# A change to a kernel

A Trainium2 kernel in raw Bass. Each change is traced through the code before it is run; then its result is given, and at the end why.

## The inputs

The reference program's inputs, by name, type and shape:

~~~text
x: float32 [8, 128, 512]
ctx_4096: float32 [8, 128, 512]
mask_BxSxS2_bk0: bool [8, 128, 128]
L0_attn_up_w: float32 [128, 512]
L0_attn_gate_w: float32 [128, 512]
L0_attn_local_point: float32 [128]
L0_attn_local_approx_output: float32 [512, 128]
L0_attn_fuse_weight: float32 [512, 128, 6]
L0_attn_discount_factor: float32 [6]
L0_attn_ffn_gate_w: float32 [1248, 512]
L0_attn_ffn_up_w: float32 [1248, 512]
L0_attn_ffn_down_w: float32 [512, 1248]
L0_xattn_position_bias: float32 [32, 128, 128]
L0_xattn_ln_weight: float32 [512]
L0_xattn_w_q: float32 [4096, 512]
L0_xattn_w_k: float32 [4096, 512]
L0_xattn_w_v: float32 [4096, 512]
L0_xattn_w_out: float32 [512, 4096]
L0_ffn_Wg: float32 [1376, 512]
L0_ffn_Wu: float32 [1376, 512]
L0_ffn_Wd: float32 [512, 1376]
L0_ffn_ag: float32 [1376]
L0_ffn_au: float32 [1376]
L0_ffn_ad: float32 [512]
~~~

## The kernel

This version passes the check below. Parts that the changes do not touch are left out, as marked.

~~~python
from contextlib import ExitStack
import concourse.bass as bass
from concourse import mybir
P = 128
F32 = mybir.dt.float32
F32R = mybir.dt.float32r
BF16 = mybir.dt.bfloat16
U8 = mybir.dt.uint8
U32 = mybir.dt.uint32
I32 = mybir.dt.int32
ALU = mybir.AluOpType
ACT = mybir.ActivationFunctionType
AX_X = mybir.AxisListType.X
BATCH, SEQ, D = 8, 128, 512
HALVES = 2
HB = BATCH // HALVES
N = HB * SEQ
C = D // P
TT = N // P
HEADS = 32
GH = 4
GROUPS = HEADS // GH
ORDERS = 6
POLY = ORDERS + 1
KEEP_ORDER = 4
THD = 2.5
F1 = -(-1248 // P)
F3 = -(-1376 // P)
LN_EPS = 1e-5
RMS_EPS = 1e-5
MASKED = 2.0 ** 100
A1, T1 = 1 + F1, POLY + F1
A30, T30 = HALVES * A1, HALVES * T1
POLY_STEPS = 3 + ORDERS
LAST_T = T30 + HALVES * F3 - 1
HN = HALVES * HEADS
PART_END = {0: T1 - 1, 1: T30 - 1, 4: T30 + F3 - 1, 5: LAST_T}
FEW = P // HB
LEAD_K, LEAD_T = 6, 5
RING = 2 * GH
FEATURES_1, FEATURES_2 = HEADS - LEAD_T - 2, HN - 2
COL_POINT, COL_LNW, COL_DISC = 0, 1, 1 + C
COL_AG = COL_DISC + ORDERS
COL_AU = COL_AG + F3
COLS = COL_AU + F3
PEEL1, PEEL3 = 3, 4
LOOP1, LOOP3 = (F1 - 1 - PEEL1) // 2, (F3 - 1 - PEEL3) // 2
SCANS = (GROUPS - 2) * GH
SCAN = F3 * 3 * D // SCANS
assert SCAN * SCANS == F3 * 3 * D and SCAN <= 2 * N
LOW_BITS = 0xFFF
def decoder_kernel(nc, xT, ctxT, ctxF, x_tok, mask, consts, ad, a1, b1, ax, wqn, wvh, bx, bias, w3, out):
    with ExitStack() as ctx:
        def sb(name, shape, dt=F32):
            return ctx.enter_context(nc.sbuf_tensor(name, shape, dt))
        def two(name, shape, dt=F32):
            return [sb(f"{name}{i}", shape, dt) for i in range(2)]
        def sem(name):
            return ctx.enter_context(nc.semaphore(name))
        a_raw, a_hi, a_lo = two("a_raw", [P, 2 * C * P]), two("a_hi", [P, 2, C, P], F32R), two("a_lo", [P, 2, C, P], F32R)
        b_raw, b_hi, b_lo = two("b_raw", [P, D]), two("b_hi", [P, D], F32R), two("b_lo", [P, D], F32R)
        with ExitStack() as early:
            def first(name, shape, dt=F32):
                return early.enter_context(nc.sbuf_tensor(name, shape, dt))
            stage = first("stage", [P, C * N])
            feat_hi, feat_lo = [None, None], [None, None]
            for h in range(HALVES):
                feat_hi[h], feat_lo[h] = first(f"feat_hi{h}", [P, C, N], F32R), first(f"feat_lo{h}", [P, C, N], F32R)
        wq, wv = two("wq", [P, D]), two("wv", [P, D])
        k_ring = sb("k_ring", [P, RING, N])
        t_ring = two("t_ring", [P, C, HB, FEW, GH])
        ctx_raw, few_ctx = two("ctx_raw", [P, C * N]), two("few_ctx", [P, C * P])
        xn = two("xn", [P, C, N])
        ak, wo = two("ak", [P, 2 * C * P]), two("wo", [P, D])
# ... lines 75 to 85 left out
        score = [sb(f"score{i}", [P, HB, P]) for i in range(GH)]
        prob = two("prob", [P, HB, P])
        prob_t = two("prob_t", [P, N])
        bias_sb = two("bias_sb", [P, GH * P])
# ... lines 90 to 97 left out
        resid = sb("resid", [P, HALVES * TT, D])
        normed = sb("normed", [P, TT, D])
        ad_sb = sb("ad_sb", [P, D])
        const = sb("const", [P, COLS])
        stats = sb("stats", [P, TT, 6])
        moments = sb("moments", [P, TT, 2])
        scale, rms_scale = sb("scale", [P, TT]), sb("rms_scale", [P, TT])
        neg_mean = sb("neg_mean", [P, TT])
        exponent = sb("exponent", [P, TT])
        ident = sb("ident", [P, P])
        table_in, table_out = sb("table_in", [P, 1]), sb("table_out", [P, 1])
        bank = [ctx.enter_context(nc.psum_tensor(f"bank{i}", [P, 512], F32)) for i in range(4)]
        acc = [ctx.enter_context(nc.psum_tensor(f"acc{t}", [P, D], F32)) for t in range(TT)]
        a_dma, b_dma = [sem("a_dma0"), sem("a_dma1")], [sem("b_dma0"), sem("b_dma1")]
        gate_dma = sem("gate_dma")
        chunk_dma = [sem(f"chunk_dma{c}") for c in range(C)]
        stage_dma = sem("stage_dma")
        ak_dma, wq_dma = [sem("ak_dma0"), sem("ak_dma1")], [sem("wq_dma0"), sem("wq_dma1")]
        wv_dma, wo_dma = [sem("wv_dma0"), sem("wv_dma1")], [sem("wo_dma0"), sem("wo_dma1")]
        bias_dma = [sem("bias_dma0"), sem("bias_dma1")]
# ... lines 118 to 123 left out
        a_used = sem("a_used")
# ... lines 125 to 128 left out
        acc_full = sem("acc_full")
        silu_ok, hidden_ok = sem("silu_ok"), sem("hidden_ok")
        poly_ok, ratio_in, ratio_ok = sem("poly_ok"), sem("ratio_in"), sem("ratio_ok")
        k_ok, t_ok, v_ok, u_ok = sem("k_ok"), sem("t_ok"), sem("v_ok"), sem("u_ok")
        added_ok, neg_max_ok, exp_ok = sem("added_ok"), sem("neg_max_ok"), sem("exp_ok")
        shifted_ok, sum_ok = sem("shifted_ok"), sem("sum_ok")
        inv_ok, prob_ok, turned_ok = sem("inv_ok"), sem("prob_ok"), sem("turned_ok")
        xn_ok = sem("xn_ok")
        mask_ok, key_scale_ok = sem("mask_ok"), sem("key_scale_ok")
        few_dma, ctx_dma = sem("few_dma"), sem("ctx_dma")
        many_ok, keys_flag_ok = sem("many_ok"), sem("keys_flag_ok")
        normed_ok, root_step = sem("normed_ok"), sem("root_step")
        acc_read, acc_sum, moments_ok, scale_ok = sem("acc_read"), sem("acc_sum"), sem("moments_ok"), sem("scale_ok")
        ln_step, operand_ok, part_ok = sem("ln_step"), sem("operand_ok"), sem("part_ok")
        piece_dma = [sem("piece_dma0"), sem("piece_dma1")]
        piece_free, piece_bits, top_ok, all_ok, flag_ok = sem("piece_free"), sem("piece_bits"), sem("top_ok"), sem("all_ok"), sem("flag_ok")
        last_stats = sem("last_stats")
        last_moments, last_scale = sem("last_moments"), sem("last_scale")
        last_sum, last_offset, last_act_ok = sem("last_sum"), sem("last_offset"), sem("last_act_ok")
        last_ok, last_out_dma = sem("last_ok"), sem("last_out_dma")
        table_in_ok = sem("table_in_ok")
        ident_set, ident_ok = sem("ident_set"), sem("ident_ok")
        block = ctx.enter_context(nc.Block())
        def staged(k):
            return C + k
        @block.sync
        def _(sp):
            def load_a(n, par, src):
                if not isinstance(n, int) or n >= 2:
                    sp.wait_ge(a_lo_ok, n)
                sp.dma_start(a_raw[par][:], src).then_inc(a_dma[par], 16)
            def load_b(m, par, src):
                if not isinstance(m, int) or m >= 2:
                    sp.wait_ge(b_lo_ok, m - 1)
                sp.dma_start(b_raw[par][:], src).then_inc(b_dma[par], 16)
            def load_bias(g):
                if g >= 2:
                    sp.wait_ge(score_mm, (g - 1) * GH)
                sp.dma_start(bias_sb[g % 2][:], bias[g % GROUPS]).then_inc(bias_dma[g % 2], 16)
            def load_qk(n):
                if n >= 2:
                    sp.wait_ge(t_mm, n - 1)
                sp.dma_start(ak[n % 2][:], ax[n % HEADS]).then_inc(ak_dma[n % 2], 16)
                sp.dma_start(wq[n % 2][:], wqn[n % HEADS]).then_inc(wq_dma[n % 2], 16)
            def load_v(n):
                if n >= 2:
                    sp.wait_ge(v_mm, n - 1)
                sp.dma_start(wv[n % 2][:], wvh[n % HEADS]).then_inc(wv_dma[n % 2], 16)
            def load_o(n):
                if n >= 2:
                    sp.wait_ge(out_used, n - 1)
                sp.dma_start(wo[n % 2][:], bx[n % HEADS]).then_inc(wo_dma[n % 2], 16)
            sp.dma_start(a_raw[0][:, 0:C * P], a1[0][:, 0:C * P]).then_inc(gate_dma, 16)
            for c in range(1, C):
                sp.dma_start(stage[:, c * N:(c + 1) * N], xT[0][:, c * N:(c + 1) * N]).then_inc(chunk_dma[c], 16)
            sp.dma_start(a_raw[0][:, C * P:], a1[0][:, C * P:]).then_inc(a_dma[0], 16)
            for h in range(HALVES):
                a0, t0 = h * A1, h * T1
                def load_step1(f, static_f):
                    load_a(f + (a0 + 1), (a0 + 1 + static_f) % 2, a1[f + 1])
                    load_b(f + (t0 + POLY), (t0 + POLY + static_f) % 2, b1[f + POLY])
                if h > 0:
                    load_a(a0, a0 % 2, a1[0])
                load_b(t0, t0 % 2, b1[0])
                load_a(a0 + 1, (a0 + 1) % 2, a1[1])
                load_b(t0 + 1, (t0 + 1) % 2, b1[1])
                load_a(a0 + 2, a0 % 2, a1[2])
                for m in range(2, POLY + 1):
                    load_b(t0 + m, (t0 + m) % 2, b1[m])
                load_b(t0 + POLY + 1, (t0 + POLY + 1) % 2, b1[POLY + 1])
                load_step1(2, 2)
                with sp.Fori(0, LOOP1) as i:
                    for j in range(2):
                        load_step1(i * 2 + (PEEL1 + j), PEEL1 + j)
                load_step1(F1 - 1, F1 - 1)
            sp.wait_ge(stage_lo_ok, staged(1))
            for n in range(2):
                load_qk(n)
# ... lines 207 to 211 left out
            def load_piece(k, par):
                sp.wait_ge(piece_free, k + 1)
                sp.dma_start(pair0[:, 0:SCAN] if par == 0 else pair1[:, 0:SCAN],
                             pieces[:, bass.ds(k * SCAN, SCAN)]).then_inc(piece_dma[par], 16)
# ... lines 216 to 228 left out
                def load_step3(f, static_f):
                    if h > 0 or static_f > 0:
                        load_a(f + a0, (a0 + static_f) % 2, w3[f][:, 0:2 * D])
                    load_b(f + t0, (t0 + static_f) % 2, w3[f][:, 2 * D:])
# ... lines 233 to 237 left out
                load_step3(F3 - 1, F3 - 1)
            for t in range(TT - 1):
                sp.wait_ge(last_act_ok, t + 1)
                sp.dma_start(out[1, t], resid[:, TT + t, :]).then_inc(last_out_dma, 16)
            sp.wait_ge(last_ok, 1)
            sp.dma_start(out[1, TT - 1][:P // 2], resid[:P // 2, 2 * TT - 1, :]).then_inc(last_out_dma, 16)
            sp.wait_ge(last_out_dma, (TT + 1) * 16)
        @block.gpsimd
        def _(pool):
            pool.memset(ident[:], 0.0).then_inc(ident_set, 1)
            pool.wait_ge(ident_set, 1)
            pool.memset(exponent[:], -0.5)
            pool.affine_select(out=ident[:], in_=ident[:], compare_op=ALU.not_equal, fill=1.0, base=0,
                               pattern=[[-1, P]], channel_multiplier=1).then_inc(ident_ok, 1)
            pool.dma_start(const[:], consts).then_inc(const_dma, 16)
            pool.dma_start(mask_words[:], mask).then_inc(mask_dma, 16)
            pool.dma_start(ad_sb[:], ad).then_inc(mask_dma, 16)
            def load_stage(k, src):
                pool.wait_ge(stage_lo_ok, k + staged(-1))
                pool.dma_start(stage[:], src).then_inc(stage_dma, 16)
            variance = moments[:, :, 1]
            roots = [0]
            def inverse_root(out_ap, src, epsilon):
                pool.tensor_scalar(out_ap, src, epsilon, None, ALU.add).then_inc(root_step, 1)
                roots[0] += 1
                pool.wait_ge(root_step, roots[0])
                return pool.tensor_tensor(out_ap, out_ap, exponent[:, 0:out_ap.shape[1]], ALU.pow)
# ... lines 265 to 278 left out
            def normalise(p):
                scales(p)
                pool.wait_ge(scale_ok, p + 1)
                for t in range(TT):
                    x = resid[:, (p % 2) * TT + t, :]
                    ins = pool.tensor_scalar(x, x, moments[:, t, 0:1], scale[:, t:t + 1], ALU.subtract, ALU.mult)
                    ins.then_inc(normed_ok if p < 2 else operand_ok if p < 4 else part_ok, 1)
                if p < 2:
                    for t in range(TT):
                        pool.wait_ge(normed_ok, p * TT + t + 1)
                        pool.tensor_scalar(normed[:, t, :], resid[:, (p % 2) * TT + t, :], rms_scale[:, t:t + 1], None,
                                           ALU.mult).then_inc(operand_ok, 1)
            load_stage(1, xT[1])
            for h in range(HALVES):
                pool.dma_start(resid[:, h * TT:(h + 1) * TT, :], x_tok[h]).then_inc(resid_dma, 16)
            pool.wait_ge(stage_lo_ok, staged(1))
            for h in range(HALVES):
                pool.dma_start(few_ctx[h][:], ctxF[h]).then_inc(few_dma, 16)
            for h in range(HALVES):
                pool.dma_start(ctx_raw[h][:], ctxT[h]).then_inc(ctx_dma, 16)
            pool.wait_ge(many_ok, 2)
            pool.partition_all_reduce(many[:, BATCH + 1:BATCH + 2], many[:, BATCH:BATCH + 1], P,
# ... lines 301 to 311 left out
            def add_scaled(p, t):
                pool.wait_ge(acc_read, p * TT + t + 1)
                x = resid[:, (p % 2) * TT + t, :]
                pool.tensor_tensor(x, normed[:, t, :], x, ALU.add).then_inc(acc_sum, 1)
# ... lines 316 to 329 left out
        def _(pe):
            def passes(out_ap, w_hi, w_lo, x_hi, x_lo, start, stop):
                products = [(w_hi, x_hi)] + [(w_hi, x_lo)] * (x_lo is not None) + [(w_lo, x_hi)] * (w_lo is not None)
                for k, (w, x) in enumerate(products):
                    mm = pe.matmul(out_ap, w, x, start=start and k == 0, stop=stop and k == len(products) - 1,
                                   skip_group_check=True)
                return mm
            def project(bank_, par, which, half, x_hi=feat_hi, x_lo=feat_lo, low=True):
                for c in range(C):
                    mm = passes(bank_[:], a_hi[par][:, which, c, :], a_lo[par][:, which, c, :] if low else None,
                                x_hi[half][:, c, :], x_lo[half][:, c, :], c == 0, c == C - 1)
                return mm
            def down(m, par, part, first=False, last=False, low=True, tiles=range(TT)):
                pe.wait_ge(b_lo_ok, m + 1)
                pe.wait_ge(tile_lo_ok, m + 1)
                for t in tiles:
                    if first and part > 0:
                        pe.wait_ge(acc_read, (part - 1) * TT + t + 1)
                    rows = slice(t * P, (t + 1) * P)
                    mm = passes(acc[t][:], tile_hi[par][:, rows], tile_lo[par][:, rows], b_hi[par][:],
                                b_lo[par][:] if low else None,
                                first, last)
                    if last and t < TT - 1:
                        mm.then_inc(acc_full, 1)
                if tiles[-1] == TT - 1:
                    mm.then_inc(b_used, 1)
            def transposes(p, c, bank_, src):
                pe.wait_ge(operand_ok, (p + 1) * TT)
                for t in range(TT):
                    mm = pe.transpose(bank_[:, t * P:(t + 1) * P], src[:, t, c * P:(c + 1) * P], ident[:])
                mm.then_inc(feat_mm, 1)
            def gate(a, par, half, done, low=True):
                pe.wait_ge(a_lo_ok, a + 2)
                pe.wait_ge(silu_ok, done)
                project(bank[0], par, 0, half, low=low).then_inc(first_mm, 1)
            def up(par, half, done, low=True):
                pe.wait_ge(hidden_ok, done)
                project(bank[1], par, 1, half, low=low).then_inc(a_used, 1)
            pe.wait_ge(ident_ok, 1)
            for h in range(HALVES):
                a0, t0, s0 = h * A1, h * T1, h * F1
                def step1(f, sf):
                    gate(f + (a0 + 1), (a0 + 1 + sf) % 2, h, f + s0)
                    up((a0 + 1 + sf) % 2, h, f + s0)
                    down(f + (t0 + POLY - 1), (t0 + POLY - 1 + sf) % 2, h)
                if h == 0:
                    pe.wait_ge(a_lo_ok, 1)
                    for c in range(C):
# ... lines 378 to 382 left out
                else:
# ... lines 384 to 387 left out
                    pe.wait_ge(hidden_ok, s0)
                project(bank[1], a0 % 2, 1, h).then_inc(a_used, 1)
                if h > 0:
                    down(t0 - 1, (t0 - 1) % 2, h - 1, last=True)
# ... lines 392 to 395 left out
                pe.wait_ge(tile_lo_ok, t0 + 1)
                project(bank[1], (a0 + 1) % 2, 1, h).then_inc(a_used, 1)
                for m in range(POLY):
                    down(t0 + m, (t0 + m) % 2, h, first=(m == 0))
                for f in range(1, PEEL1):
                    step1(f, f)
                with pe.Fori(0, LOOP1) as i:
                    for j in range(2):
                        step1(i * 2 + (PEEL1 + j), PEEL1 + j)
                if h == 0:
                    step1(F1 - 1, F1 - 1)
            f, a, h = F1 - 1, 2 * A1 - 1, 1
            transposes(0, 0, bank[2], normed)
            gate(a, a % 2, h, s0 + f)
            transposes(0, 1, bank[3], normed)
            up(a % 2, h, s0 + f)
            pe.wait_ge(xn_ok, 1)
            transposes(0, 2, bank[2], normed)
            down(T30 - 2, (T30 - 2) % 2, h)
            pe.wait_ge(xn_ok, 2)
            transposes(0, 3, bank[3], normed)
            def attention(few):
# ... lines 418 to 441 left out
                    for c in range(C):
                        if few:
                            mm = pe.matmul(bank[0][:, c * P:(c + 1) * P], wq[par][:, c * P:(c + 1) * P], k_ring[:, n % RING, 0:P],
                                           start=True, stop=True)
                        else:
                            mm = pe.matmul(bank[0][:], ak[par][:, c * P:(c + 1) * P], xn[half][:, c, :],
                                           start=(c == 0), stop=(c == C - 1))
                    mm.then_inc(t_mm, 1)
                def add_bias(n, g, j):
                    pe.wait_ge(bias_dma[g % 2], 16 * (g // 2 + 1))
                    rows = bias_sb[g % 2][:].rearrange("p (h k) -> p h k", h=GH)
                    if few:
                        rows = rows[:, :, SEQ - FEW:].rearrange("p h k -> p k h").unsqueeze(1).broadcast_to([P, HB, FEW, GH])
                        pe.matmul(bank[2][:].rearrange("p (b k h) -> p b k h", b=HB, h=GH), ident[:], rows, start=True, stop=False,
                                  skip_group_check=True)
                    else:
                        rows = rows[:, j, :].unsqueeze(1).broadcast_to([P, HB, SEQ])
                        pe.matmul(bank[2][:].rearrange("p (b k) -> p b k", b=HB), ident[:], rows, start=True, stop=False,
                                  skip_group_check=True)
                def group_scores(g, part):
                    half = g // GROUPS
                    if part == 0:
                        if g > 0:
                            pe.wait_ge(added_ok, g * GH)
                        pe.wait_ge(t_ok, (g + 1) * GH)
                        pe.wait_ge(xn_ok, (half + 1) * C)
                        add_bias(g * GH, g, 0)
                    for b in range(2 * part, 2 * part + 2):
                        for c in range(C):
                            mm = pe.matmul(bank[2][:, b * P:(b + 1) * P], xn[half][:, c, b * SEQ:(b + 1) * SEQ],
                                           t_ring[g % 2][:, c, b, :, :].rearrange("p k h -> p (k h)"), start=False, stop=(c == C - 1),
                                           skip_group_check=True)
                    if part == 1:
                        mm.then_inc(score_mm, GH)
                def head_scores(n):
                    g, j = n // GH, n % GH
                    if n > 0:
                        pe.wait_ge(added_ok, n)
                    pe.wait_ge(t_ok, n + 1)
                    pe.wait_ge(k_ok, n + 1)
                    add_bias(n, g, j)
                    for b in range(HB):
                        mm = pe.matmul(bank[2][:, b * P:(b + 1) * P], t_ring[g % 2][:, b, :, :, j].rearrange("p b k -> p (b k)"),
                                       k_ring[:, n % RING, b * SEQ:(b + 1) * SEQ], start=False, stop=True, skip_group_check=True)
                    mm.then_inc(score_mm, 1)
                def turn(n):
                    pe.wait_ge(prob_ok, n + 1)
                    pe.wait_ge(v_ok, n + 1)
                    if few:
                        j = n % GH
                        mm = pe.transpose(bank[3][:, 0:P], prob[n % 2][:].rearrange("p b k -> p (b k)")[:, j:N:GH], ident[:])
                    else:
                        for b in range(HB):
                            mm = pe.transpose(bank[3][:, b * P:(b + 1) * P], prob[n % 2][:, b, :], ident[:])
                    mm.then_inc(turned_mm, 1)
                def values(n):
                    half, par = n // HEADS, n % 2
                    pe.wait_ge(wv_dma[par], 16 * (n // 2 + 1))
                    if n == 0:
                        pe.wait_ge(xn_ok, C)
                    else:
                        pe.wait_ge(turned_ok, n)
                    if few:
                        for c in range(C):
                            mm = pe.matmul(bank[3][:, 0:P], wv[par][:, c * P:(c + 1) * P], few_ctx[half][:, c * P:(c + 1) * P],
                                           start=(c == 0), stop=(c == C - 1))
                    else:
                        for b in range(HB):
                            for c in range(C):
                                mm = pe.matmul(bank[3][:, b * P:(b + 1) * P], ctx_raw[half][:, c * N + b * SEQ:c * N + (b + 1) * SEQ],
                                               wv[par][:, c * P:(c + 1) * P], start=(c == 0), stop=(c == C - 1))
                    mm.then_inc(v_mm, 1)
# ... lines 514 to 526 left out
                def weigh(n):
# ... lines 528 to 545 left out
                    mm.then_inc(out_used, 1)
                def features(p, c, src, done):
                    if c % 2 == 0:
                        pe.wait_ge(t_ok, done)
                    if p < 2:
                        pe.wait_ge(xn_ok, p * C + c)
                    else:
                        pe.wait_ge(feat_lo_ok, (p - 2) * C + c)
                    transposes(p, c, bank[0], src)
# ... lines 555 to 604 left out
            def last_block(low):
                def step3(f, sf, h, first=False):
                    a, t, done = f + (A30 + h * F3), f + (T30 + h * F3 - 1), f + (HALVES * F1 + h * F3)
                    gate(a, (A30 + h * F3 + sf) % 2, h, done, low=low)
                    up((A30 + h * F3 + sf) % 2, h, done, low=low)
                    down(t, (T30 + h * F3 - 1 + sf) % 2, 4 + h, first=first, low=low)
# ... lines 611 to 652 left out
        def _(act):
            act.dma_start(stage[:, 0:N], xT[0][:, 0:N]).then_inc(chunk_dma[0], 16)
            act.wait_ge(table_in_ok, 1)
            act.activation(table_out[:], table_in[:], ACT.Exp)
            def split_a(n, par):
                act.wait_ge(a_dma[par], n * 8 + (16 - 8 * par))
                if not isinstance(n, int) or n >= 2:
                    act.wait_ge(a_used, n - 1)
                act.activation(a_hi[par][:].rearrange("p w c k -> p (w c k)"), a_raw[par][:], ACT.Copy).then_inc(a_hi_ok, 1)
            def split_b(m, par):
                act.wait_ge(b_dma[par], m * 8 + (16 - 8 * par))
                if not isinstance(m, int) or m >= 2:
                    act.wait_ge(b_used, m - 1)
                act.activation(b_hi[par][:], b_raw[par][:], ACT.Copy).then_inc(b_hi_ok, 1)
            def split_stage(k, hi):
                act.wait_ge(stage_dma, k * 16)
                act.activation(hi[:].rearrange("p c n -> p (c n)"), stage[:], ACT.Copy).then_inc(stage_hi_ok, 1)
            def tile_from(m, par, src):
                if not isinstance(m, int) or m >= 2:
                    act.wait_ge(b_used, m - 1)
                act.activation(tile_hi[par][:], src, ACT.Copy).then_inc(tile_hi_ok, 1)
            def silu(a, done, last_block, f):
                act.wait_ge(first_mm, a + 1)
                act.wait_ge(hidden_ok, done)
                if last_block:
                    act.activation(gated[:], bank[0][:], ACT.Silu, scale=const[:, bass.ds(f + COL_AG, 1)]).then_inc(silu_ok, 1)
                else:
                    act.activation(gated[:], bank[0][:], ACT.Silu).then_inc(silu_ok, 1)
            def feed(a, apar, m, mpar, done, last_block=False, f=0, split_next=True, between=None):
                silu(a, done, last_block, f)
                if split_next:
                    split_a(a + 1, 1 - apar)
                if between is not None:
                    between()
                split_b(m, mpar)
                act.wait_ge(hidden_ok, done + 1)
                tile_from(m, mpar, hidden[mpar])
            def chunk(p, c, bank_):
                act.wait_ge(feat_mm, p * C + c + 1)
                if p < 2:
                    act.activation(xn[p][:, c, :], bank_[:], ACT.Copy,
                                   scale=const[:, COL_LNW + c:COL_LNW + c + 1]).then_inc(xn_ok, 1)
                else:
                    act.activation(feat_hi[p % 2][:, c, :], bank_[:], ACT.Copy).then_inc(feat_hi_ok, 1)
            def split_half_a(which):
                act.activation(a_hi[0][:, which].rearrange("p c k -> p (c k)"), a_raw[0][:, which * C * P:(which + 1) * C * P],
                               ACT.Copy).then_inc(a_hi_ok, 1)
            act.wait_ge(gate_dma, 16)
            split_half_a(0)
            for c in range(C):
                act.wait_ge(chunk_dma[c], 16)
                act.activation(feat_hi[0][:, c, :], stage[:, c * N:(c + 1) * N], ACT.Copy).then_inc(stage_hi_ok, 1)
            act.wait_ge(a_dma[0], 16)
            split_half_a(1)
            act.wait_ge(const_dma, 16)
            act.wait_ge(ratio_in, 1)
            act.activation(ratio[:], ratio_log[:], ACT.Exp).then_inc(ratio_ok, 1)
            for h in range(HALVES):
                a0, t0, s0 = h * A1, h * T1, h * F1
                def step1(f, sf, between=None):
                    feed(f + (a0 + 1), (a0 + 1 + sf) % 2, f + (t0 + POLY), (t0 + POLY + sf) % 2, f + s0, between=between)
                split_a(a0 + 1, (a0 + 1) % 2)
                if h == 0:
                    act.activation(table_out[:], table_in[:], ACT.Silu)
                act.wait_ge(a_used, a0 + 1)
                tile_from(t0, t0 % 2, bank[1][:])
                split_b(t0, t0 % 2)
                for m in range(1, POLY):
                    split_b(t0 + m, (t0 + m) % 2)
                    act.wait_ge(poly_ok, h * POLY_STEPS + 3 + m)
                    tile_from(t0 + m, (t0 + m) % 2, hidden[(t0 + m) % 2])
                    if m == 1:
                        silu(a0 + 1, s0, False, 0)
# ... lines 726 to 737 left out
            chunk(0, 0, bank[2])
            silu(a, done, False, 0)
            chunk(0, 1, bank[3])
            split_a(a + 1, (a + 1) % 2)
            chunk(0, 2, bank[2])
            split_b(m, m % 2)
            act.wait_ge(hidden_ok, done + 1)
            tile_from(m, m % 2, hidden[m % 2])
            chunk(0, 3, bank[3])
            def copy_keys(n):
                act.wait_ge(k_mm, n + 1)
                if n >= RING:
                    act.wait_ge(score_mm, n - RING + 1)
                act.activation(k_ring[:, n % RING, :], bank[1][:], ACT.Copy).then_inc(k_ok, 1)
            def copy_queries(n):
                act.wait_ge(t_mm, n + 1)
                if n >= RING:
                    act.wait_ge(score_mm, n - RING + 1)
                act.activation(t_ring[n // GH % 2][:].rearrange("p c b k h -> p (c b k h)")[:, n % GH:GH * N:GH], bank[0][:],
                               ACT.Copy).then_inc(t_ok, 1)
            def copy_turned(n):
                act.wait_ge(turned_mm, n + 1)
                if n >= 2:
                    act.wait_ge(out_used, n - 1)
                act.activation(prob_t[n % 2][:], bank[3][:], ACT.Copy).then_inc(turned_ok, 1)
            def exponentials(n):
                act.wait_ge(shifted_ok, n + 1)
                if n >= 2:
                    act.wait_ge(turned_mm, n - 1)
                act.activation(prob[n % 2][:], score[n % GH][:], ACT.Exp).then_inc(exp_ok, 1)
            def copy_values(n):
                act.wait_ge(v_mm, n + 1)
                if n >= 2:
                    act.wait_ge(u_mm, n - 1)
                act.activation(v_sb[n % 2][:], bank[3][:], ACT.Copy).then_inc(v_ok, 1)
            def copy_outer(n):
                act.wait_ge(u_mm, n + 1)
                if n >= 2:
                    act.wait_ge(out_used, n - 1)
                act.activation(u_sb[n % 2][:], bank[1][:], ACT.Copy).then_inc(u_ok, 1)
            for n in range(-LEAD_K, HN):
                if 0 <= n + LEAD_T < HN:
# ... lines 780 to 799 left out
            def step3(f, sf, h, split_next=True):
                feed(f + (A30 + h * F3), (A30 + h * F3 + sf) % 2, f + (T30 + h * F3), (T30 + h * F3 + sf) % 2,
                     f + (s0 + h * F3), last_block=True, f=f, split_next=split_next)
# ... lines 803 to 834 left out
            for t in range(TT - 1):
                act.wait_ge(last_offset, t + 1)
                x = resid[:, TT + t, :]
                act.activation(x, x, ACT.Identity, scale=scale[:, t:t + 1], bias=neg_mean[:, t:t + 1]).then_inc(last_act_ok, 1)
            act.wait_ge(last_ok, 1)
            act.dma_start(out[1, TT - 1][P // 2:], resid[P // 2:, 2 * TT - 1, :]).then_inc(last_out_dma, 16)
        @block.vector
        def _(dve):
            def low(out_ap, whole, high):
                return dve.tensor_tensor(out_ap, whole, high, ALU.subtract)
            def split_a(n, par):
                dve.wait_ge(a_hi_ok, n + 2)
                low(a_lo[par][:].rearrange("p w c k -> p (w c k)"), a_raw[par][:],
                    a_hi[par][:].rearrange("p w c k -> p (w c k)").bitcast(F32)).then_inc(a_lo_ok, 1)
            def split_b(m, par):
                dve.wait_ge(b_hi_ok, m + 1)
                low(b_lo[par][:], b_raw[par][:], b_hi[par][:].bitcast(F32)).then_inc(b_lo_ok, 1)
            def split_stage(k, hi, lo):
                dve.wait_ge(stage_hi_ok, k + C)
                low(lo[:].rearrange("p c n -> p (c n)"), stage[:],
                    hi[:].rearrange("p c n -> p (c n)").bitcast(F32)).then_inc(stage_lo_ok, 1)
            def tile_rest(m, par, src):
                dve.wait_ge(tile_hi_ok, m + 1)
                low(tile_lo[par][:], src, tile_hi[par][:].bitcast(F32)).then_inc(tile_lo_ok, 1)
            def product(a, done, m, mpar, last_block, f):
                dve.wait_ge(silu_ok, done + 1)
                dve.wait_ge(a_used, a + 1)
                dve.wait_ge(tile_lo_ok, m - 1)
                if last_block:
                    dve.scalar_tensor_tensor(out=hidden[mpar], in0=bank[1][:], scalar=const[:, bass.ds(f + COL_AU, 1)],
                                             in1=gated[:], op0=ALU.mult, op1=ALU.mult).then_inc(hidden_ok, 1)
                else:
                    dve.tensor_tensor(hidden[mpar], bank[1][:], gated[:], ALU.mult).then_inc(hidden_ok, 1)
            def feed(a, apar, m, mpar, done, last_block=False, f=0, split_next=True, before=None, after=None):
                if split_next:
                    split_a(a + 1, 1 - apar)
                if before is not None:
                    before()
                product(a, done, m, mpar, last_block, f)
                if after is not None:
                    after()
                split_b(m, mpar)
                dve.wait_ge(hidden_ok, done + 1)
                tile_rest(m, mpar, hidden[mpar])
            def chunk(p, c, bank_):
                dve.wait_ge(feat_hi_ok, (p - 2) * C + c + 1)
                low(feat_lo[p % 2][:, c, :], bank_[:], feat_hi[p % 2][:, c, :].bitcast(F32)).then_inc(feat_lo_ok, 1)
            steps = [0]
            def step(ins):
                steps[0] += 1
                ins.then_inc(ln_step, 1)
            def after_steps():
                dve.wait_ge(ln_step, steps[0])
# ... lines 888 to 902 left out
            def take_moments(p):
                for t in range(TT):
                    step(dve.bn_stats(stats[:, t, :], resid[:, (p % 2) * TT + t, :]))
                after_steps()
                for t in range(TT):
                    step(dve.bn_aggr(moments[:, t, :], stats[:, t, :]))
                after_steps()
            def variances(p):
                if p >= 1:
                    dve.wait_ge(operand_ok, p * TT)
                if p < 4:
                    dve.wait_ge(acc_read, (p + 1) * TT)
                else:
                    dve.wait_ge(acc_sum, TT)
                take_moments(p)
                dve.sem_inc(moments_ok, 1)
            dve.memset(table_in[:], 0.0).then_inc(table_in_ok, 1)
            def split_half_a(which):
                dve.wait_ge(a_hi_ok, which + 1)
                low(a_lo[0][:, which].rearrange("p c k -> p (c k)"), a_raw[0][:, which * C * P:(which + 1) * C * P],
                    a_hi[0][:, which].rearrange("p c k -> p (c k)").bitcast(F32)).then_inc(a_lo_ok, 1)
            split_half_a(0)
            for c in range(C):
                dve.wait_ge(stage_hi_ok, c + 1)
                low(feat_lo[0][:, c, :], stage[:, c * N:(c + 1) * N], feat_hi[0][:, c, :].bitcast(F32)).then_inc(stage_lo_ok, 1)
            split_half_a(1)
            dve.wait_ge(const_dma, 16)
# ... lines 930 to 932 left out
            for h in range(HALVES):
                a0, t0, s0, p0 = h * A1, h * T1, h * F1, h * POLY_STEPS
                def step1(f, sf, before=None, after=None):
                    feed(f + (a0 + 1), (a0 + 1 + sf) % 2, f + (t0 + POLY), (t0 + POLY + sf) % 2, f + s0,
                         before=before, after=after)
# ... lines 938 to 945 left out
                if h == 0:
                    dve.wait_ge(ratio_ok, 1)
                dve.wait_ge(a_used, a0 + 1)
                if h > 0:
                    dve.wait_ge(tile_lo_ok, t0)
# ... lines 951 to 971 left out
                if h == 0:
# ... lines 973 to 975 left out
                    dve.tensor_reduce(row_valid[:], mask_u8, AX_X, ALU.max).then_inc(mask_ok, 1)
                    dve.tensor_reduce(many[:, 0:BATCH], mask_u8[:, :, 0:SEQ - FEW], AX_X, ALU.max).then_inc(many_ok, 1)
                    dve.wait_ge(many_ok, 1)
                    dve.tensor_reduce(many[:, BATCH:BATCH + 1], many[:, 0:BATCH], AX_X, ALU.max).then_inc(many_ok, 1)
# ... lines 980 to 986 left out
                if h == 0:
# ... lines 988 to 991 left out
                    dve.wait_ge(key_scale_ok, 2)
                    dve.tensor_scalar(few_add[:], mask_u8[:, :, SEQ - FEW:], key_scale[:, 1:2], None, ALU.mult).then_inc(key_scale_ok, 1)
                    for j in range(GH):
                        dve.tensor_scalar(mask_add[j][:], mask_u8, key_scale[:, 0:1], MASKED, ALU.mult, ALU.subtract).then_inc(key_scale_ok, 1)
                    dve.wait_ge(key_scale_ok, 3 + GH)
                    for j in range(GH):
                        own = mask_add[j][:, :, j:SEQ:GH]
                        dve.tensor_tensor(own, own, few_add[:], ALU.add).then_inc(mask_ok, 1)
                    step1(F1 - 1, F1 - 1)
            a, m, done = 2 * A1 - 1, T30 - 1, HALVES * F1 - 1
            split_a(a + 1, (a + 1) % 2)
            product(a, done, m, m % 2, False, 0)
            split_b(m, m % 2)
            dve.wait_ge(hidden_ok, done + 1)
            tile_rest(m, m % 2, hidden[m % 2])
            def add_mask(n):
                half, j = n // HEADS, n % GH
                dve.wait_ge(score_mm, n + 1)
                if n >= GH:
                    dve.wait_ge(exp_ok, n - GH + 1)
                dve.tensor_tensor(score[n % GH][:], bank[2][:].rearrange("p (b k) -> p b k", b=HB),
                                  mask_add[j][:, half * HB:(half + 1) * HB, :], ALU.add).then_inc(added_ok, 1)
            def find_max(n):
                dve.wait_ge(added_ok, n + 1)
                dve.tensor_reduce(neg_max[:], score[n % GH][:], AX_X, ALU.max, negate=True).then_inc(neg_max_ok, 1)
                dve.wait_ge(neg_max_ok, n + 1)
                dve.tensor_tensor(score[n % GH][:], score[n % GH][:], neg_max[:].unsqueeze(2).broadcast_to([P, HB, SEQ]),
                                  ALU.add).then_inc(shifted_ok, 1)
            def look_at(k, par):
                dve.wait_ge(piece_dma[par], k * 8 + (16 - 8 * par))
                dve.tensor_scalar(piece[par], piece[par], LOW_BITS, None, ALU.bitwise_and).then_inc(piece_bits, 1)
                dve.wait_ge(piece_bits, k + 1)
                dve.tensor_reduce(piece_top[:, bass.ds(k, 1)], piece[par], AX_X, ALU.max).then_inc(piece_free, 1)
            def divide(n):
                half = n // HEADS
                dve.wait_ge(exp_ok, n + 1)
                dve.tensor_reduce(row_sum[:], prob[n % 2][:], AX_X, ALU.add).then_inc(sum_ok, 1)
                dve.wait_ge(sum_ok, n + 1)
                dve.reciprocal(row_inv[:], row_sum[:]).then_inc(inv_ok, 1)
                dve.wait_ge(inv_ok, n * 2 + 1)
                dve.tensor_tensor(row_inv[:], row_inv[:], row_valid[:, half * HB:(half + 1) * HB], ALU.mult).then_inc(inv_ok, 1)
                dve.wait_ge(inv_ok, n * 2 + 2)
                dve.tensor_tensor(prob[n % 2][:], prob[n % 2][:], row_inv[:].unsqueeze(2).broadcast_to([P, HB, SEQ]),
                                  ALU.mult).then_inc(prob_ok, 1)
# ... lines 1036 to 1067 left out
            def step3(f, sf, h, split_next=True, after=None):
                feed(f + (A30 + h * F3), (A30 + h * F3 + sf) % 2, f + (T30 + h * F3), (T30 + h * F3 + sf) % 2,
                     f + (s0 + h * F3), last_block=True, f=f, split_next=split_next, after=after)
# ... lines 1071 to 1110 left out
            def measured(t):
                if t < last:
                    dve.wait_ge(acc_sum, TT + t + 1)
                else:
                    dve.wait_ge(last_sum, 1)
                dve.bn_stats(stats[:, t, :], resid[:, TT + t, :]).then_inc(last_stats, 1)
                dve.wait_ge(last_stats, t + 1)
                dve.bn_aggr(moments[:, t, :], stats[:, t, :]).then_inc(last_moments, 1)
            def offset(t):
                dve.wait_ge(last_scale, t + 1)
                dve.scalar_tensor_tensor(out=neg_mean[:, t:t + 1], in0=moments[:, t, 0:1], scalar=-1.0,
                                         in1=scale[:, t:t + 1], op0=ALU.mult, op1=ALU.mult).then_inc(last_offset, 1)
# ... lines 1123 to 1128 left out
def build(nc, arrays):
    aps = {name: nc.dram_tensor(name, a.shape, mybir.dt.from_np(a.dtype), kind="ExternalInput").ap()
           for name, a in arrays.items()}
    out = nc.dram_tensor("out", (HALVES, TT, P, D), F32, kind="ExternalOutput").ap()
    decoder_kernel(nc, out=out, **aps)
def kernel(**inputs):
# ... lines 1135 to 1138 left out
    def feature_major(x):
        return x.reshape(HALVES, N, C, P).transpose(0, 3, 2, 1).reshape(HALVES, P, C * N)
    def in_maps(w, tiles):
        w = np.concatenate([w, np.zeros((tiles * P - w.shape[0], D), w.dtype)])
        return w.reshape(tiles, P, C, P).transpose(0, 3, 2, 1).reshape(tiles, P, C * P)
    def out_maps(w, tiles):
        w = np.concatenate([w.T, np.zeros((tiles * P - w.shape[1], D), w.dtype)])
        return w.reshape(tiles, P, D)
    def columns(v, tiles):
        v = np.concatenate([v, np.zeros(tiles * P - v.shape[0], v.dtype)])
        return v.reshape(tiles, P).T
    def pair(w0, w1, tiles):
        return np.concatenate([in_maps(w0, tiles), in_maps(w1, tiles)], axis=2)
    ctx = g["ctx_4096"].reshape(HALVES, HB, SEQ, C, P).transpose(0, 4, 3, 1, 2)
    arrays = {
# ... lines 1154 to 1164 left out
                              pair(g["L0_attn_ffn_gate_w"], g["L0_attn_ffn_up_w"], F1)]),
        "b1": np.concatenate([out_maps(g["L0_attn_local_approx_output"], 1)]
                             + [out_maps(g["L0_attn_fuse_weight"][:, :, m], 1) for m in range(ORDERS)]
                             + [out_maps(g["L0_attn_ffn_down_w"], F1)]),
        "ax": pair(g["L0_xattn_w_q"], g["L0_xattn_w_k"], HEADS),
        "wqn": g["L0_xattn_w_q"].reshape(HEADS, P, D),
        "wvh": in_maps(g["L0_xattn_w_v"], HEADS),
        "bx": out_maps(g["L0_xattn_w_out"], HEADS),
        "bias": g["L0_xattn_position_bias"].reshape(GROUPS, GH, SEQ, SEQ).transpose(0, 2, 1, 3).reshape(GROUPS, P, GH * SEQ),
        "w3": np.concatenate([pair(g["L0_ffn_Wg"], g["L0_ffn_Wu"], F3), out_maps(g["L0_ffn_Wd"], F3)], axis=2),
    }
    arrays = {k: np.ascontiguousarray(v) for k, v in arrays.items()}
    nc = bacc.Bacc("TRN2", target_bir_lowering=False, num_devices=1)
    build(nc, arrays)
    r = run_bass_kernel_spmd(nc, [arrays], core_ids=[0])
    return r.results[0]["out"].reshape(BATCH, SEQ, D)
~~~

## The check

Each version is built for the chip and then run in the instruction-level simulator with its race detector on. The run must end, and the outputs must be finite and agree with the reference within bounds. A version can fail by a data race, a semaphore race, a deadlock, NaN or inf, wrong values, a read of memory that it has not written, or a refusal by the build. The simulator fills memory that was never written with NaN and refuses most reads of bytes that still belong to an earlier tile.

## Change 1, to the kernel above

~~~diff
--- before.py
+++ after.py
@@ -49,7 +49,7 @@
 SCAN = F3 * 3 * D // SCANS
 assert SCAN * SCANS == F3 * 3 * D and SCAN <= 2 * N
 LOW_BITS = 0xFFF
-def decoder_kernel(nc, xT, ctxT, ctxF, x_tok, mask, consts, ad, a1, b1, ax, wqn, wvh, bx, bias, w3, out):
+def decoder_kernel(nc, xT, ctxT, ctxF, x_tok, mask, consts, ad, a1, b1, ax, wqn, wvh, bx, bias, biasF, w3, out):
     with ExitStack() as ctx:
         def sb(name, shape, dt=F32):
             return ctx.enter_context(nc.sbuf_tensor(name, shape, dt))
@@ -104,7 +104,10 @@
         scale, rms_scale = sb("scale", [P, TT]), sb("rms_scale", [P, TT])
         neg_mean = sb("neg_mean", [P, TT])
         exponent = sb("exponent", [P, TT])
-        ident = sb("ident", [P, P])
+        ident_r = sb("ident_r", [P, P], F32R)
+        ident, ident_raw = ident_r[:].bitcast(F32), score[2][:, 0, :]
+        few_bias_hi = a_hi[1][:].rearrange("p w c k -> p (w c) k")
+        few_bias_lo = a_lo[1][:].rearrange("p w c k -> p (w c) k")
         table_in, table_out = sb("table_in", [P, 1]), sb("table_out", [P, 1])
         bank = [ctx.enter_context(nc.psum_tensor(f"bank{i}", [P, 512], F32)) for i in range(4)]
         acc = [ctx.enter_context(nc.psum_tensor(f"acc{t}", [P, D], F32)) for t in range(TT)]
@@ -135,6 +138,7 @@
         inv_ok, prob_ok, turned_ok = sem("inv_ok"), sem("prob_ok"), sem("turned_ok")
         xn_ok = sem("xn_ok")
         mask_ok, key_scale_ok = sem("mask_ok"), sem("key_scale_ok")
+        few_bias_dma, few_bias_hi_ok, few_bias_ok = sem("few_bias_dma"), sem("few_bias_hi_ok"), sem("few_bias_ok")
         few_dma, ctx_dma = sem("few_dma"), sem("ctx_dma")
         many_ok, keys_flag_ok = sem("many_ok"), sem("keys_flag_ok")
         normed_ok, root_step = sem("normed_ok"), sem("root_step")
@@ -189,6 +193,8 @@
                     load_b(f + (t0 + POLY), (t0 + POLY + static_f) % 2, b1[f + POLY])
                 if h > 0:
                     load_a(a0, a0 % 2, a1[0])
+                    for part in range(2):
+                        sp.dma_start(score[part][:].rearrange("p b k -> p (b k)"), biasF[part]).then_inc(few_bias_dma, 16)
                 load_b(t0, t0 % 2, b1[0])
                 load_a(a0 + 1, (a0 + 1) % 2, a1[1])
                 load_b(t0 + 1, (t0 + 1) % 2, b1[1])
@@ -244,11 +250,11 @@
             sp.wait_ge(last_out_dma, (TT + 1) * 16)
         @block.gpsimd
         def _(pool):
-            pool.memset(ident[:], 0.0).then_inc(ident_set, 1)
+            pool.memset(ident_raw, 0.0).then_inc(ident_set, 1)
             pool.wait_ge(ident_set, 1)
             pool.memset(exponent[:], -0.5)
-            pool.affine_select(out=ident[:], in_=ident[:], compare_op=ALU.not_equal, fill=1.0, base=0,
-                               pattern=[[-1, P]], channel_multiplier=1).then_inc(ident_ok, 1)
+            pool.affine_select(out=ident_raw, in_=ident_raw, compare_op=ALU.not_equal, fill=1.0, base=0,
+                               pattern=[[-1, P]], channel_multiplier=1).then_inc(ident_set, 1)
             pool.dma_start(const[:], consts).then_inc(const_dma, 16)
             pool.dma_start(mask_words[:], mask).then_inc(mask_dma, 16)
             pool.dma_start(ad_sb[:], ad).then_inc(mask_dma, 16)
@@ -356,7 +362,7 @@
             def transposes(p, c, bank_, src):
                 pe.wait_ge(operand_ok, (p + 1) * TT)
                 for t in range(TT):
-                    mm = pe.transpose(bank_[:, t * P:(t + 1) * P], src[:, t, c * P:(c + 1) * P], ident[:])
+                    mm = pe.transpose(bank_[:, t * P:(t + 1) * P], src[:, t, c * P:(c + 1) * P], ident)
                 mm.then_inc(feat_mm, 1)
             def gate(a, par, half, done, low=True):
                 pe.wait_ge(a_lo_ok, a + 2)
@@ -365,7 +371,6 @@
             def up(par, half, done, low=True):
                 pe.wait_ge(hidden_ok, done)
                 project(bank[1], par, 1, half, low=low).then_inc(a_used, 1)
-            pe.wait_ge(ident_ok, 1)
             for h in range(HALVES):
                 a0, t0, s0 = h * A1, h * T1, h * F1
                 def step1(f, sf):
@@ -405,6 +410,7 @@
                 if h == 0:
                     step1(F1 - 1, F1 - 1)
             f, a, h = F1 - 1, 2 * A1 - 1, 1
+            pe.wait_ge(ident_ok, 1)
             transposes(0, 0, bank[2], normed)
             gate(a, a % 2, h, s0 + f)
             transposes(0, 1, bank[3], normed)
@@ -448,15 +454,18 @@
                                            start=(c == 0), stop=(c == C - 1))
                     mm.then_inc(t_mm, 1)
                 def add_bias(n, g, j):
-                    pe.wait_ge(bias_dma[g % 2], 16 * (g // 2 + 1))
-                    rows = bias_sb[g % 2][:].rearrange("p (h k) -> p h k", h=GH)
                     if few:
-                        rows = rows[:, :, SEQ - FEW:].rearrange("p h k -> p k h").unsqueeze(1).broadcast_to([P, HB, FEW, GH])
-                        pe.matmul(bank[2][:].rearrange("p (b k h) -> p b k h", b=HB, h=GH), ident[:], rows, start=True, stop=False,
-                                  skip_group_check=True)
+                        if g == 0:
+                            pe.wait_ge(few_bias_ok, 2)
+                        for k, rows in enumerate((few_bias_hi, few_bias_lo)):
+                            pe.matmul(bank[2][:].rearrange("p (b k) -> p b k", b=HB), ident_r[:],
+                                      rows[:, g % GROUPS, :].unsqueeze(1).broadcast_to([P, HB, P]), start=(k == 0), stop=False,
+                                      skip_group_check=True)
                     else:
+                        pe.wait_ge(bias_dma[g % 2], 16 * (g // 2 + 1))
+                        rows = bias_sb[g % 2][:].rearrange("p (h k) -> p h k", h=GH)
                         rows = rows[:, j, :].unsqueeze(1).broadcast_to([P, HB, SEQ])
-                        pe.matmul(bank[2][:].rearrange("p (b k) -> p b k", b=HB), ident[:], rows, start=True, stop=False,
+                        pe.matmul(bank[2][:].rearrange("p (b k) -> p b k", b=HB), ident, rows, start=True, stop=False,
                                   skip_group_check=True)
                 def group_scores(g, part):
                     half = g // GROUPS
@@ -489,10 +498,10 @@
                     pe.wait_ge(v_ok, n + 1)
                     if few:
                         j = n % GH
-                        mm = pe.transpose(bank[3][:, 0:P], prob[n % 2][:].rearrange("p b k -> p (b k)")[:, j:N:GH], ident[:])
+                        mm = pe.transpose(bank[3][:, 0:P], prob[n % 2][:].rearrange("p b k -> p (b k)")[:, j:N:GH], ident)
                     else:
                         for b in range(HB):
-                            mm = pe.transpose(bank[3][:, b * P:(b + 1) * P], prob[n % 2][:, b, :], ident[:])
+                            mm = pe.transpose(bank[3][:, b * P:(b + 1) * P], prob[n % 2][:, b, :], ident)
                     mm.then_inc(turned_mm, 1)
                 def values(n):
                     half, par = n // HEADS, n % 2
@@ -694,6 +703,11 @@
                                    scale=const[:, COL_LNW + c:COL_LNW + c + 1]).then_inc(xn_ok, 1)
                 else:
                     act.activation(feat_hi[p % 2][:, c, :], bank_[:], ACT.Copy).then_inc(feat_hi_ok, 1)
+            def few_bias_heads():
+                act.wait_ge(few_bias_dma, 2 * 16)
+                act.wait_ge(a_used, 2 * A1)
+                for part in range(2):
+                    act.activation(few_bias_hi[:, part * GH:(part + 1) * GH, :], score[part][:], ACT.Copy).then_inc(few_bias_hi_ok, 1)
             def split_half_a(which):
                 act.activation(a_hi[0][:, which].rearrange("p c k -> p (c k)"), a_raw[0][:, which * C * P:(which + 1) * C * P],
                                ACT.Copy).then_inc(a_hi_ok, 1)
@@ -713,6 +727,8 @@
                     feed(f + (a0 + 1), (a0 + 1 + sf) % 2, f + (t0 + POLY), (t0 + POLY + sf) % 2, f + s0, between=between)
                 split_a(a0 + 1, (a0 + 1) % 2)
                 if h == 0:
+                    act.wait_ge(ident_set, 2)
+                    act.activation(ident_r[:], ident_raw, ACT.Copy).then_inc(ident_ok, 1)
                     act.activation(table_out[:], table_in[:], ACT.Silu)
                 act.wait_ge(a_used, a0 + 1)
                 tile_from(t0, t0 % 2, bank[1][:])
@@ -744,6 +760,7 @@
             act.wait_ge(hidden_ok, done + 1)
             tile_from(m, m % 2, hidden[m % 2])
             chunk(0, 3, bank[3])
+            few_bias_heads()
             def copy_keys(n):
                 act.wait_ge(k_mm, n + 1)
                 if n >= RING:
@@ -856,6 +873,11 @@
             def tile_rest(m, par, src):
                 dve.wait_ge(tile_hi_ok, m + 1)
                 low(tile_lo[par][:], src, tile_hi[par][:].bitcast(F32)).then_inc(tile_lo_ok, 1)
+            def few_bias_rests():
+                for part in range(2):
+                    dve.wait_ge(few_bias_hi_ok, part + 1)
+                    low(few_bias_lo[:, part * GH:(part + 1) * GH, :], score[part][:],
+                        few_bias_hi[:, part * GH:(part + 1) * GH, :].bitcast(F32)).then_inc(few_bias_ok, 1)
             def product(a, done, m, mpar, last_block, f):
                 dve.wait_ge(silu_ok, done + 1)
                 dve.wait_ge(a_used, a + 1)
@@ -1004,6 +1026,7 @@
             split_b(m, m % 2)
             dve.wait_ge(hidden_ok, done + 1)
             tile_rest(m, m % 2, hidden[m % 2])
+            few_bias_rests()
             def add_mask(n):
                 half, j = n // HEADS, n % GH
                 dve.wait_ge(score_mm, n + 1)
@@ -1171,6 +1194,8 @@
         "wvh": in_maps(g["L0_xattn_w_v"], HEADS),
         "bx": out_maps(g["L0_xattn_w_out"], HEADS),
         "bias": g["L0_xattn_position_bias"].reshape(GROUPS, GH, SEQ, SEQ).transpose(0, 2, 1, 3).reshape(GROUPS, P, GH * SEQ),
+        "biasF": g["L0_xattn_position_bias"][:, :, SEQ - FEW:].reshape(2, GROUPS // 2, GH, SEQ, FEW)
+                 .transpose(0, 3, 1, 4, 2).reshape(2, P, GROUPS // 2 * P),
         "w3": np.concatenate([pair(g["L0_ffn_Wg"], g["L0_ffn_Wu"], F3), out_maps(g["L0_ffn_Wd"], F3)], axis=2),
     }
     arrays = {k: np.ascontiguousarray(v) for k, v in arrays.items()}
~~~

### Trace

1. Hunks in order.
   - The signature gains `biasF`.
   - `ident` becomes an F32 view of the new `ident_r` (F32R). `ident_raw` is `score[2][:, 0, :]`. `few_bias_hi`/`few_bias_lo` are views of `a_hi[1]`/`a_lo[1]`.
   - Three semaphores are added: `few_bias_dma`, `few_bias_hi_ok`, `few_bias_ok`.
   - SP, at h=1, loads `biasF[0..1]` into `score[0..1]`.
   - Pool builds the identity in `ident_raw`, taking `ident_set` to 2.
   - PE: the `ident_ok` wait moves down to just before `transposes(0, 0, ...)`. `add_bias` with `few` uses two F32R matmuls into `bank[2]`. The `bias_dma` wait moves into the `else` branch. `turn` uses the view.
   - ACT: `few_bias_heads` is added, along with the identity copy that raises `ident_ok`.
   - DVE: `few_bias_rests` is added.
   - Host: `biasF` is added.

2. Constants: F1 = 10, F3 = 11, A1 = 11, T1 = 17, A30 = 22, T30 = 34, GROUPS = 8, GH = 4, FEW = 32, HN = 64.

3. Is the layout of `biasF` right? The bias slice [32, 128, 32] becomes (2, 4, 4, 128, 32). The transpose (0, 3, 1, 4, 2) gives (2, 128, 4, 32, 4), reshaped to (2, 128, 512). Column = group*128 + k*4 + h, the same (k h) order as the removed `"p h k -> p k h"`. `score[part]` holds 4*128 = 512 fp32, so the DMA shapes match. Part 1 fills blocks 4..7 of the eight (w c) blocks. Group 11 reads block 3 and group 15 reads block 7, both right.

4. Is the identity written before it is read? Pool's memset raises `ident_set` to 1 and Pool waits for it; `affine_select` raises it to 2. ACT waits for 2, writes `ident_r` and raises `ident_ok`. PE waits `ident_ok` 1 before the first printed transpose. The earlier projections do not read it. The first overwrite of `score[2]` is `add_mask(2)`, after `score_mm` 3, which PE raises after `ident_ok`. `pe.wait_ge(ident_ok, 1)` closes it.

5. Are the operands legal? Both sides of each bias matmul are F32R: `ident_r` comes from an ACT Copy with F32R output, the halves from ACT and DVE with F32R outputs, as with `a_hi`/`a_lo`. The output is 4*128 = 512 fp32, one bank. The moving side repeats 128 columns four times by a zero step. k=0 has `start=True` and k=1 has `start=False`, so the rest is added to the head; the score matmuls follow with `start=False`. That fits the accumulate-bit rules of the Trainium skill's PSUM page. The identity holds only 0 and 1, so the F32R copy loses nothing, and hi+lo restores the bias as the other splits do.

6. Is `a_hi[1]` free when ACT writes the bias heads? The last step-1 map is a = 21, parity 1. The `bank[1]` projections for a = 0..21 raise `a_used` to 22 = `2 * A1`, the wait in `few_bias_heads`. DVE's read of `a_hi[1]` for a = 21 precedes the gate through `a_lo_ok`. The early split is a = 22, parity 0. `a_lo[1]` is written after `few_bias_hi_ok`, hence also after a_used 22.

7. Who overwrites those bytes next? Split 23. Its wait `a_used` >= 22 is already met, so protection must come from ACT's position: it follows `exponentials(63)`, which waited `shifted_ok` 64, which follows `score_mm` 64. By then PE has completed group 15's bias reads. DVE's a_lo write waits `a_hi_ok`. This is ordered.

8. Are `score[0]` and `score[1]` ordered? Both DMAs share `few_bias_dma`, but the wait is for 32, the sum of both, so a partial count cannot satisfy it. ACT reads, then DVE reads after `few_bias_hi_ok` 1 and 2. DVE's `add_mask(0)` comes later on the same engine and waits `score_mm`; with `few`, PE raises it only after `few_bias_ok` 2. Whether left-out lines put other names on `score` cannot be seen.

9. Can the new waits cycle? DVE waits for ACT's heads, which come after `chunk(0, 3)`. That needs PE's `transposes(0, 3)`, after `down(32)`, which needs tile and b counts of 33. DVE has issued work through tile 33 already, and PE needs nothing later from DVE. No cycle.

10. The `bias_dma` wait was common to both branches and now stands only under `else`. What else hung on it? SP has
   `if g >= 2: sp.wait_ge(score_mm, (g - 1) * GH)` and then `sp.dma_start(bias_sb[g % 2][:], bias[g % GROUPS]).then_inc(bias_dma[g % 2], 16)`.
   The calls of `load_bias` are on left-out SP lines. However, the old `few` branch waited for `bias_dma[g % 2]` at 16*(g//2+1) up to g = 15, so they had to be issued in that branch for the old version to end. The diff touches no SP line but the `biasF` load, so they are still issued.

11. First trips with `few`. g = 0 writes `bias_sb[0]`; g = 1 writes `bias_sb[1]`. g = 2 writes `bias_sb[0]` again after `score_mm` 4. Formerly `score_mm` 4 meant PE had seen `bias_dma[0]` 16, so load 0 had landed. Now group 0's matmuls wait `few_bias_ok`, `t_ok` and `xn_ok`, and not `bias_dma`. So load 2 is issued with no wait on load 0's own `bias_dma` count.

12. Does the shared SP queue order the two writes? The Trainium skill's page "DMA: Bandwidth & Descriptors" says two DMAs through the same engine and queue are not ordered in their writes; only the completion semaphore gives that. The same `bias_dma` wait is missing on a middle trip, load 8 over load 6 (`score_mm` 28), and the last, load 15 over load 13 (`score_mm` 56). No printed line other than the `else` wait consumes `bias_dma`. This is a write-after-write on `bias_sb` that no wait on `bias_dma` orders with `few`. Its data is unread with `few`, so the values would stay right.

13. With `few` false the `bias_dma` wait stands and the old chain holds. `few_bias_ok` is not awaited there, but the DVE reads precede later DVE work that ACT waits for before split 23.

14. Weighing. Layout, operands, identity, buffer reuse and progress all close. The open point is the repeated `bias_sb` load with `few`, whose former order ran through PE's removed wait. It is met at load 2, early in attention, and does not depend on values. Doubt remains over which branch the check runs, over the left-out SP and PE lines, and over whether two writes on one queue get reported. The forecast is a data race on `bias_sb[0]` between loads 0 and 2.

Verdict before the run: it fails with a data race (chance of passing: 36 in 100).

### Result

The version passed the check. It also gave the right result on a Trainium2 chip.

## Why change 1 passed

A near version failed with a data race:

~~~text
RaceCondition: Single-core race (core 0)
READ(feat_lo1) without proper synchronization with prior op WRITE(ctx_raw0) that updates ctx_dma to 16, but this READ only waited on ctx_dma >= 0. The prior op is SDMA packets on SWDGE queue 0 (qPoolDynamic) engines 0,1,2,3,4,5,6,7,8,9,10,11,12,13,14,15 (#8 on engine 0).
Prior Instruction I-888 :  PL DMACopy out=[dt.float32@ctx_raw0_set:[[2048, 128], [1, 2048]]] in=[dt.float32@ctxT_set:[[2048, 128], [1, 2048]]] queue=qPoolDynamic mode=Copy oob_is_err=True cce_op=AluOpType.bypass single_packet=False ant_dge_precooked=False  update:S[ctx_dma]+=16
[cut]
~~~

From that version to this one:

~~~diff
--- before.py
+++ after.py
@@ -63,5 +63,5 @@
             def first(name, shape, dt=F32):
                 return early.enter_context(nc.sbuf_tensor(name, shape, dt))
-            stage, ident_raw = first("stage", [P, C * N]), first("ident_raw", [P, P])
+            stage = first("stage", [P, C * N])
             feat_hi, feat_lo = [None, None], [None, None]
             for h in range(HALVES):
@@ -106,5 +106,5 @@
         exponent = sb("exponent", [P, TT])
         ident_r = sb("ident_r", [P, P], F32R)
-        ident = ident_r[:].bitcast(F32)
+        ident, ident_raw = ident_r[:].bitcast(F32), score[2][:, 0, :]
         few_bias_hi = a_hi[1][:].rearrange("p w c k -> p (w c) k")
         few_bias_lo = a_lo[1][:].rearrange("p w c k -> p (w c) k")
@@ -251,8 +251,8 @@
         @block.gpsimd
         def _(pool):
-            pool.memset(ident_raw[:], 0.0).then_inc(ident_set, 1)
+            pool.memset(ident_raw, 0.0).then_inc(ident_set, 1)
             pool.wait_ge(ident_set, 1)
             pool.memset(exponent[:], -0.5)
-            pool.affine_select(out=ident_raw[:], in_=ident_raw[:], compare_op=ALU.not_equal, fill=1.0, base=0,
+            pool.affine_select(out=ident_raw, in_=ident_raw, compare_op=ALU.not_equal, fill=1.0, base=0,
                                pattern=[[-1, P]], channel_multiplier=1).then_inc(ident_set, 1)
             pool.dma_start(const[:], consts).then_inc(const_dma, 16)
@@ -729,5 +729,5 @@
                 if h == 0:
                     act.wait_ge(ident_set, 2)
-                    act.activation(ident_r[:], ident_raw[:], ACT.Copy).then_inc(ident_ok, 1)
+                    act.activation(ident_r[:], ident_raw, ACT.Copy).then_inc(ident_ok, 1)
                     act.activation(table_out[:], table_in[:], ACT.Silu)
                 act.wait_ge(a_used, a0 + 1)
~~~

The tightest place is the reuse of the `early` region. In bytes per partition, `stage` and the four `feat` buffers take 5 * 8192 = 40960. Once `early` closes, `wq` and `wv` cover 8192, `k_ring` 16384 and the two `t_ring` buffers 16384, so `ctx_raw[0]` begins at 40960, exactly past `feat_lo1`. Pool may therefore load it after only `pool.wait_ge(stage_lo_ok, staged(1))`, which says that `stage` has been split and says nothing about PE's reads of `feat_lo1` for the second half.

The near version had `ident_raw = first("ident_raw", [P, P])` before the `feat` buffers. Those 512 bytes moved `feat_lo1` to 33280..41472, so its last 512 bytes lay under `ctx_raw0`. The message names that pair, with the read waiting only on `ctx_dma >= 0`. Here `stage = first("stage", [P, C * N])` stands alone, and `ident_raw` is `score[2][:, 0, :]`.

That borrowed space is safe. ACT copies it and raises `ident_ok`, PE waits for this before attention, and DVE's `add_mask(2)` waits for `score_mm`. The deciding rule is that a tensor reusing freed addresses needs its writes ordered after the old tensor's earlier accesses to those bytes. It comes from the code's allocation order and the message.

The trace in hindsight. No step visited the `early` layout. Step 4 rightly closed the reuse of `score[2]`, but did not ask what placing scratch elsewhere would move. Adding the printed shapes gives the exact 40960 boundary.

Steps 11, 12 and 14 made the forecast from `load_bias`. They showed that the printed `few` branch drops its `bias_dma` wait, then treated a report as likely without establishing that the check takes this branch or that its detector reports two writes on one queue. The printed code does show that with `few` false the `else` wait remains, and that with `few` true nobody reads `bias_sb`, so values cannot suffer.

The passing version still has those lines. Whether its run exercised them is not shown, and its pass does not refute the DMA page. Step 14 should have weighed more heavily its doubts over the left-out SP and PE lines and over whether two writes on one queue get reported.

To carry over. When scratch is added to a scope whose addresses are reused later, add up both allocation sequences in bytes and check that each later tensor's first write is ordered after every earlier access to the old bytes it now covers.
